# A change to a kernel

A Trainium2 kernel in raw Bass. Each change is traced through the code before it is run; then its result is given, and at the end why.

## The inputs

The reference program's inputs, by name, type and shape:

~~~text
x: float32 [4, 256, 128]
ctx_512: float32 [4, 256, 64]
L0_attn_in_w_cls: float32 [384, 128]
L0_attn_in_b_cls: float32 [384]
L0_attn_out_w_cls: float32 [128, 128]
L0_attn_out_b_cls: float32 [128]
L0_attn_in_w_loc: float32 [384, 128]
L0_attn_in_b_loc: float32 [384]
L0_attn_out_w_loc: float32 [128, 128]
L0_attn_out_b_loc: float32 [128]
L0_xattn_Wk: float32 [128, 128]
L0_xattn_bk: float32 [128]
L0_xattn_Wq: float32 [128, 128]
L0_xattn_bq: float32 [128]
L0_xattn_Wv: float32 [128, 128]
L0_xattn_bv: float32 [128]
L0_xattn_Wck: float32 [64, 128]
L0_xattn_bck: float32 [128]
L0_xattn_Wcq: float32 [128, 128]
L0_xattn_bcq: float32 [128]
L0_xattn_Wcv: float32 [64, 128]
L0_xattn_bcv: float32 [128]
L0_xattn_Wp: float32 [128, 128]
L0_xattn_bp: float32 [128]
L0_ffn_norm_weight: float32 [128]
L0_ffn_router_weight: float32 [16, 128]
L0_ffn_router_bias: float32 [16]
L0_ffn_fc1_weight: float32 [16, 512, 128]
L0_ffn_fc1_bias: float32 [16, 512]
L0_ffn_fc2_weight: float32 [16, 128, 512]
L0_ffn_fc2_bias: float32 [16, 128]
L1_attn_w_ln_z: float32 [128, 128]
L1_attn_b_ln_z: float32 [128]
L1_attn_w_dt: float32 [128, 128]
L1_attn_b_dt: float32 [128]
L1_attn_w_y: float32 [128, 128]
L1_attn_b_y: float32 [128]
L1_attn_w_yact: float32 [128, 128]
L1_attn_b_yact: float32 [128]
L1_attn_h0: float32 [128]
L1_attn_w_fc: float32 [512, 128]
L1_attn_b_fc: float32 [512]
L1_attn_w_fcact: float32 [512, 128]
L1_attn_b_fcact: float32 [512]
L1_attn_w_out: float32 [128, 512]
L1_attn_b_out: float32 [128]
L1_attn_g_sio: float32 [128]
L1_attn_g_ffn: float32 [128]
L1_xattn_Wq: float32 [128, 128]
L1_xattn_bq: float32 [128]
L1_xattn_Wk: float32 [64, 128]
L1_xattn_bk: float32 [128]
L1_xattn_Wv: float32 [64, 128]
L1_xattn_bv: float32 [128]
L1_xattn_Wo: float32 [128, 128]
L1_xattn_bo: float32 [128]
L1_ffn_Wr: float32 [128, 8]
L1_ffn_W1: float32 [8, 128, 192]
L1_ffn_W2: float32 [8, 192, 128]
L1_ffn_W3: float32 [8, 128, 192]
~~~

## The kernel

This version passes the check below. Parts that the changes do not touch are left out, as marked.

~~~python
import concourse.bass as bass
from concourse import mybir
from collections import namedtuple
from contextlib import ExitStack
F32 = mybir.dt.float32
BF16 = mybir.dt.bfloat16
U32 = mybir.dt.uint32
ALU = mybir.AluOpType
ACT = mybir.ActivationFunctionType
AX = mybir.AxisListType
BATCH, SEQ, D = 4, 256, 128
CTX_D = 64
HEADS, HD = 16, 8
WIN = 16
P = 128
TILES = BATCH * SEQ // P
# ... lines 17 to 19 left out
CAP = TOK // E0
PAIRS = E0 // 2
FT = F0 // P
# ... lines 23 to 29 left out
LN_EPS, MOE_EPS, RMS_EPS = 1e-5, 1e-5, 1e-6
# ... lines 31 to 60 left out
    def __init__(self, kind, b, name, qT, kvT, rows, w, cols, vrow, out=None, first=None):
        self.kind, self.b, self.name = kind, b, name
        self.qT, self.kvT, self.rows = qT, kvT, rows
        self.w, self.cols, self.vrow = w, cols, vrow
# ... lines 65 to 69 left out
def memory(nc, ctx):
# ... lines 71 to 76 left out
    m.dve_done, m.dve_count = ctx.enter_context(nc.semaphore("dve_done")), [0]
# ... lines 78 to 80 left out
    m.bank = [ctx.enter_context(nc.psum_tensor(f"bank{i}", [P, 512], F32)) for i in range(8)]
    m.w128 = sb("w128", [P, len(W128), D])
# ... lines 83 to 85 left out
    m.cols = sb("cols", [P, len(COLS)])
# ... lines 87 to 93 left out
    m.w_fc = sb("w_fc", [P, FF])
    m.w_act = sb("w_act", [P, FF])
# ... lines 96 to 104 left out
    m.ident = sb("ident", [P, P])
# ... lines 106 to 119 left out
    m.hid = sb("hid", [P, 2, 512])
    m.rden = sb("rden", [P, QT, HEADS])
    m.y = [sb(f"y{i}", [P, QT, D]) for i in range(2)]
    m.yT = sb("yT", [P, SEQ])
# ... lines 124 to 126 left out
    m.rstd = sb("rstd", [P, TILES])
    m.veps = sb("veps", [P, TILES])
# ... lines 129 to 131 left out
def col(m, name):
    return m.cols[:, COLS.index(name):COLS.index(name) + 1]
# ... lines 134 to 137 left out
def w128(m, name):
    return m.w128[:, W128.index(name), :]
# ... lines 140 to 149 left out
def chain(engine, sem, count=None):
    count = [0] if count is None else count
    def link(ins):
        count[0] += 1
        ins.then_inc(sem, 1)
        engine.wait_ge(sem, count[0])
    return link
class ClassToken:
    def __init__(self, nc, m, dram, ctx):
        self.nc, self.m, self.dram = nc, m, dram
        def sem(n):
            m.stage_sems.append(nc.alloc_semaphore("pre_" + n))
            return m.stage_sems[-1]
# ... lines 163 to 182 left out
    def sync(self, sp, slot):
        m, dram = self.m, self.dram
        if slot == 0:
            sp.dma_start(m.xT[0][:, :], dram["xT"]).then_inc(self.in_x, 16)
            sp.dma_start(m.w128[:, :, :], dram["w128"]).then_inc(self.in_w, 16)
            sp.dma_start(m.cols[:, HEAD_COLS:], dram["cols"][:, HEAD_COLS:]).then_inc(self.in_c, 16)
            by_head = dram["cols"].rearrange("(d g h) c -> g d h c", d=HD, g=2)
            for g in range(2):
                sp.dma_start(m.cols[P // 2 * g:P // 2 * (g + 1), 0:HEAD_COLS], by_head[g, :, :, 0:HEAD_COLS]).then_inc(self.in_c, 16)
# ... lines 192 to 197 left out
        if slot in S_LOADS:
# ... lines 199 to 204 left out
            if i == FC_PARTS:
                sp.dma_start(m.w_fc[:, :], dram["w_fcT"]).then_inc(m.mlp_loaded, 16)
            if i == FC_PARTS + 1:
                sp.dma_start(m.w_act[:, :], dram["w_actT"]).then_inc(m.mlp_loaded, 16)
# ... lines 209 to 259 left out
    def tensor(self, pe, slot):
        m, t, B = self.m, self.nc.tensor, self.m.bank
# ... lines 262 to 265 left out
        if slot == S_CLS[0]:
            t.matmul(B[3][:, 0:BATCH], w128(m, "cls_q"), m.xT[0][:, 0:TOK:SEQ], start=True, stop=True).then_inc(self.s_q, 1)
# ... lines 268 to 270 left out
            for i in range(TILES):
                t.matmul(B[2 + 3 * (i // 4)][:, (i % 4) * D:(i % 4 + 1) * D], m.xT[0][:, i * P:(i + 1) * P],
                         w128(m, "cls_v"), start=True, stop=True).then_inc(self.s_v, 1)
# ... lines 274 to 302 left out
    def scalar(self, act, slot):
        m, s, B = self.m, self.nc.scalar, self.m.bank
        link = chain(act, self.achain, self.act_count)
# ... lines 306 to 308 left out
        if slot == S_CLS[0] + 1:
            act.wait_ge(self.s_q, 1)
            link(s.activation(self.q4[:, :], B[3][:, 0:BATCH], ACT.Identity, bias=scol(m, "cls_q"), scale=SCALE))
            for c in range(2):
                act.wait_ge(self.s_k, c + 1)
                s.activation(self.kc[:, 512 * c:512 * c + 512], B[c][:, :], ACT.Identity,
                             bias=col(m, "cls_k")).then_inc(self.s_ke, 1)
        if slot == S_CLS[1] + 5:
            act.wait_ge(self.s_nm, 1)
            for b in range(BATCH):
                link(s.activation(self.pc[:, b, :], B[3 + b // 2][0:HEADS, (b % 2) * SEQ:(b % 2 + 1) * SEQ], ACT.Exp,
                                  bias=self.negm[:, b:b + 1], accum_out=self.den[:, b:b + 1]))
            s.copy(self.rd[:, :], self.den[:, :]).then_inc(self.s_ex, 1)
    def vector(self, dve, slot):
        m, v, B = self.m, self.nc.vector, self.m.bank
        link = chain(dve, m.dve_done, m.dve_count)
        if slot == 0:
# ... lines 326 to 328 left out
            for name in H128[0:2]:
                v.tensor_copy(half_dim_head(h128(m, name)), dim_half_head(w128(m, name))).then_inc(self.halves, 1)
        if slot == S_CLS[0] + 1:
            for name in H128[2:]:
                v.tensor_copy(half_dim_head(h128(m, name)), dim_half_head(w128(m, name))).then_inc(self.halves, 1)
            dve.wait_ge(self.const, 8)
            dve.wait_ge(self.achain, 2)
            v.tensor_tensor(self.qblk[:, :, :], self.hmask[:, :].unsqueeze(1).broadcast_to([P, BATCH, HEADS]),
                            self.q4[:, :].unsqueeze(2).broadcast_to([P, BATCH, HEADS]), ALU.mult).then_inc(self.s_qe, 1)
            dve.wait_ge(self.in_rows, 16)
            for c in range(2):
                dve.wait_ge(self.s_v, 4 * c + 4)
                v.tensor_tensor(self.vc[:, 4 * c:4 * c + 4, :], B[2 + 3 * c][:, :].rearrange("p (t e) -> p t e", e=D),
                                row(m, "cls_v").unsqueeze(1).broadcast_to([P, 4, D]), ALU.add).then_inc(self.s_ve, 1)
# ... lines 343 to 351 left out
        if slot == S_CLS[1] + 6:
            dve.wait_ge(self.s_ex, 1)
            link(v.reciprocal(self.negm[:, :], self.rd[:, :]))
            v.tensor_tensor(self.pc[:, :, :], self.pc[:, :, :], self.negm[:, :].unsqueeze(2).broadcast_to([HEADS, BATCH, SEQ]),
                            ALU.mult).then_inc(self.s_pn, 1)
# ... lines 357 to 359 left out
        if slot == S_CLS[3] + 1:
            dve.wait_ge(self.m1_full, self.m1_no["cls", 1] + 1)
            v.tensor_tensor(self.cx[:, :, :], B[7][:, 0:BATCH * HEADS].rearrange("p (b h) -> p b h", h=HEADS),
                            self.hmask[:, :].unsqueeze(1).broadcast_to([P, BATCH, HEADS]), ALU.mult).then_inc(self.m1_read, 1)
            dve.wait_ge(self.m1_read, self.m1_no["cls", 1] + 1)
            v.tensor_reduce(self.cc[:, :], self.cx[:, :, :], AX.X, ALU.add).then_inc(self.s_cxe, 1)
        if slot == S_CLS[4] + 1:
            dve.wait_ge(self.m1_full, self.m1_no["cls", 2] + 1)
            v.tensor_tensor(m.cls_z[:, :, :], B[7][0:1, :].rearrange("p (b d) -> p b d", d=D),
                            m.x[0][0:1, 0:TILES:QT, :], ALU.add).then_inc(self.m1_read, 1)
# ... lines 370 to 384 left out
F_GATED = 8
# ... lines 386 to 415 left out
def keep_warm(nc, m, bank, times):
    for _ in range(times):
        nc.tensor.matmul(bank[:, :], m.identb[:, :], m.causal_qk[:, 0:4, :], start=True, stop=True)
# ... lines 419 to 432 left out
def attention_pipeline(nc, m, jobs, tag, max_banks, side=None, then=None, cleared=False, fill=16, dve_first=False, tight=False):
# ... lines 434 to 443 left out
    B = m.bank
# ... lines 445 to 452 left out
    def kept_by(engine, n, heads=HEADS):
# ... lines 454 to 456 left out
    scaled = [n for n in outs if jobs[n].out["xT"] is None]
# ... lines 458 to 465 left out
    with ctx:
        def sem(n):
            m.stage_sems.append(nc.alloc_semaphore(tag + n))
            return m.stage_sems[-1]
# ... lines 470 to 540 left out
        def _(pool):
            g = nc.gpsimd
            two = [P, 2, SEQ]
            def splitting(n, step):
# ... lines 545 to 554 left out
                if step == 1:
                    g.tensor_copy(parts[:, 3:6:2, 0, :], parts[:, 0, 0:1, :].broadcast_to(two)).then_inc(split, 1)
                    g.tensor_copy(parts[:, 1:3, 1, :], parts[:, 0, 1:2, :].broadcast_to(two)).then_inc(split, 1)
# ... lines 558 to 566 left out
                if step == 5 and j.out:
# ... lines 568 to 570 left out
                    g.tensor_tensor(m.xres[:, t, :], j.out["x"][:, t, :],
                                    row(m, j.out["bias"]).unsqueeze(1).broadcast_to([P, QT, D]),
                                    ALU.add).then_inc(res_ready, 1)
# ... lines 574 to 593 left out
            for slot in range(slots):
# ... lines 595 to 606 left out
                if n is not None and jobs[n].out:
# ... lines 608 to 610 left out
                    if n in scaled:
                        scaled_variance(nc, m.veps[:, QT:2 * QT], m.mv[:, 0:QT, 1], MOE_EPS).then_inc(veps_ready, 1)
                    g.tensor_scalar(m.veps[:, 0:QT], m.mv[:, 0:QT, 1], LN_EPS, None, ALU.add).then_inc(veps_ready, 1)
                    pool.wait_ge(veps_ready, i + 1 + sum(k <= n for k in scaled))
# ... lines 615 to 620 left out
        def _(pe):
            t = nc.tensor
            for slot in range(slots):
# ... lines 624 to 742 left out
                for k in range(QT):
                    n, r = inside(slot, S_PV + k)
                    if n is not None and r % 4 == 0:
# ... lines 746 to 762 left out
                        for a, b in zip(cuts, cuts[1:]):
                            for i in range(4):
                                h = 4 * g + i
                                lo = (g // 2) * SEQ
                                ins = t.matmul(PV[n % len(PV)][32 * i:32 * i + 32, lo + a:lo + b],
                                               m.vaug[n % 4][:, k, h, :], m.prob[h % 8][:, o0 + a - q0:o0 + b - q0],
                                               start=(k == 0 and g % 2 == 0), stop=(k == 1 and g % 2 == 1),
                                               skip_group_check=True)
# ... lines 771 to 775 left out
        def _(act):
            s = nc.scalar
            for slot in range(slots):
# ... lines 779 to 781 left out
                if n is not None:
# ... lines 783 to 787 left out
                    s.activation(m.qk32[n % 2][:, SEQ:2 * SEQ], M0[:, SEQ:2 * SEQ], ACT.Identity,
                                 bias=j.cols[1]).then_inc(m0_read, 1)
# ... lines 790 to 796 left out
                if n is not None:
# ... lines 798 to 802 left out
                    s.sem_inc(nmT_in, 1)
                n = late(slot, YT, 1)
                if n is not None and jobs[n].out:
# ... lines 806 to 809 left out
                    s.copy(m.yT[:, :], M0[:, 0:SEQ]).then_inc(m0_read, 1)
                    act.wait_ge(m0_read, m0_no["yt", n] + 1)
                    s.sem_inc(yT_in, 1)
                n = late(slot, X1T, 1)
                if n is not None and n in x1ts:
# ... lines 815 to 818 left out
                    s.sem_inc(x1T_in, 1)
# ... lines 820 to 836 left out
        def _(dve):
            v = nc.vector
            link = chain(dve, m.dve_done, m.dve_count)
            def split_first():
# ... lines 841 to 845 left out
                v.tensor_copy(parts[:, 3:6:2, 0, :], parts[:, 0, 0:1, :].broadcast_to(two)).then_inc(split, 1)
                v.tensor_copy(parts[:, 1:3, 1, :], parts[:, 0, 1:2, :].broadcast_to(two)).then_inc(split, 1)
# ... lines 848 to 856 left out
            for slot in range(slots):
# ... lines 858 to 862 left out
                if n is not None:
# ... lines 864 to 875 left out
                    v.sem_inc(v_in, 1)
# ... lines 877 to 882 left out
                if n is not None:
# ... lines 884 to 898 left out
                    v.sem_inc(y_ready, 1)
                n = late(slot, OUT, 1)
                if n is not None and jobs[n].out:
# ... lines 902 to 906 left out
                    v.tensor_tensor(m.z[:, :, :], M1[:, 0:SEQ].rearrange("p (q d) -> p q d", q=QT),
                                    m.xres[:, ts, :], ALU.add).then_inc(m1_read, 1)
# ... lines 909 to 941 left out
                if n is not None and r < len(jobs[n].units):
# ... lines 943 to 947 left out
                    v.tensor_reduce(m.nmax[n % 2][:, qt, h0:h0 + nh],
                                    MX[c % NMX][:, 0:nh * (k1 - k0)].rearrange("p (h k) -> p h k", h=nh),
                                    AX.X, ALU.max, negate=True).then_inc(max_read, 1)
            if then:
                then.vector_on(dve)
def layer0_attention(nc, m, dram):
    with ExitStack() as ctx:
# ... lines 955 to 958 left out
        for b in range(BATCH):
            j = Job(LOCAL, b, "local", m.xT[0], m.xT[0], P, (h128(m, "loc_q"), h128(m, "loc_k"), w128(m, "loc_v")),
                    (scol(m, "loc_q"), col(m, "loc_k")), row(m, "loc_v"),
                    out=dict(w=w128(m, "loc_o"), bias="loc_o", x=m.x[0], y=m.x[1], xT=m.xT[1], cls=True, wait=None))
            j.out_of = None
            jobs.append(j)
        for b in range(BATCH):
# ... lines 966 to 969 left out
            j = Job(FULL, b, "cross", m.xT[1], m.ctxT, CTX_D, (h128(m, "cross_q"), h64(m, "cross_k"), w64(m, "cross_v")),
                    (scol(m, "cross_q"), col(m, "cross_k")), row(m, "cross_v"), first=True,
                    out=dict(w=w128(m, "self_o"), bias="self_o", x=m.x[1], y=m.x[2], xT=None, cls=False, wait=b + 1))
# ... lines 973 to 976 left out
def layer1_cross(nc, m, router, last_norm, top2):
    jobs = []
    for b in range(BATCH):
        j = Job(FULL, b, "enc", m.xT[1], m.ctxT, CTX_D, (h128(m, "enc_q"), h64(m, "enc_k"), w64(m, "enc_v")),
                (scol(m, "enc_q"), col(m, "enc_k")), row(m, "enc_v"),
                out=dict(w=w128(m, "enc_o"), bias="enc_o", x=m.x[1], y=m.x[2], xT=m.xT[0], cls=False, wait=None))
# ... lines 983 to 986 left out
def expert_choice(nc, m, dram, ctx, rec):
    part = Core()
    sem = lambda n: m.ctx.enter_context(nc.semaphore("moe_" + n))
    sb = lambda n, s, d=F32: ctx.enter_context(nc.sbuf_tensor("moe_" + n, s, d))
    B = m.bank
# ... lines 992 to 996 left out
    xn = a[:, 16384:17408].rearrange("p (t d) -> p t d", t=TILES)
    xnl = bf(17408, 1536).rearrange("p (l t d) -> p l t d", l=3, t=TILES)
    xeT = a[:, 18944:19968]
    xnT = m.xT[0]
# ... lines 1001 to 1020 left out
    gate = sb("gate", [P, TILES, E0])
# ... lines 1022 to 1035 left out
    hid = [m.hid[:, i, :].rearrange("p (a b c) -> p a b c", a=2, c=CAP) for i in range(2)]
# ... lines 1037 to 1051 left out
    x2, x3 = m.x[2], m.x[0]
# ... lines 1053 to 1083 left out
    def gpsimd(pool, slot):
        g = nc.gpsimd
        link = chain(pool, pchain, pool_count)
# ... lines 1087 to 1097 left out
        g.tensor_tensor(pmod[:, :], pmod[:, :], pm64[:, :], ALU.add).then_inc(const, 1)
# ... lines 1099 to 1106 left out
        g.sem_inc(const, 1)
# ... lines 1108 to 1119 left out
    def gpsimd_on(pool):
        g = nc.gpsimd
        link = chain(pool, pchain, pool_count)
# ... lines 1123 to 1132 left out
        for k in range(4):
# ... lines 1134 to 1136 left out
            g.tensor_tensor(m.rms[:, ts], m.veps[:, ts], m.eps[:, 0:1].broadcast_to([P, 2]), ALU.pow).then_inc(rms_ready, 1)
            pool.wait_ge(rms_ready, k + 1)
        rec.gpsimd_on(pool)
    def turned(bank, first, last, done):
        for i in range(first, last):
            ins = nc.tensor.transpose(bank[:, (i - first) * P:(i - first + 1) * P], m.x[1][:, i, :], m.ident[:, :])
        ins.then_inc(done, 1)
# ... lines 1144 to 1147 left out
    def tensor(pe, slot):
        t, M1 = nc.tensor, B[7]
        if slot == S_NORM_COL:
            pe.wait_ge(part.m1_read, part.m1_no["norm_col", 0])
            t.transpose(M1[:, 0:P], row(m, "moe_norm"), m.ident[:, :]).then_inc(part.m1_full, 1)
# ... lines 1153 to 1164 left out
    def tensor_on(pe):
# ... lines 1166 to 1172 left out
        for q in range(QT):
            t.transpose(B[4][:, q * P:(q + 1) * P], logits[:, q * P:(q + 1) * P], m.ident[:, :]).then_inc(lgT_mm, 1)
# ... lines 1175 to 1179 left out
        t.matmul(B[2][:, 1:2], of_expert[:, :], ranks[:, 0, SEQ - 1:SEQ], start=False, stop=True, skip_group_check=True).then_inc(count_mm, 1)
# ... lines 1181 to 1249 left out
    def scalar(act, slot):
# ... lines 1251 to 1259 left out
        for k, (at, sequences) in enumerate(S_ROUTED):
# ... lines 1261 to 1264 left out
    def scalar_on(act):
# ... lines 1266 to 1271 left out
        s.activation(gate[:, :, :], lgT[:, :, :], ACT.Exp).then_inc(ex_in, 1)
# ... lines 1273 to 1275 left out
        for r in range(PAIRS):
# ... lines 1277 to 1279 left out
            s.activation(hact[r % 2][:, :, :, :], hid[r % 2][:, :, :, :], ACT.Gelu).then_inc(h_act, 1)
# ... lines 1281 to 1287 left out
    def vector(dve, slot):
        v = nc.vector
        link = chain(dve, m.dve_done, m.dve_count)
# ... lines 1291 to 1297 left out
        for i, at in enumerate(S_MERGE):
            if slot == at:
                draw(link, three, pooled[:, 0:CAP], three, i)
    def vector_on(dve):
        v = nc.vector
        link = chain(dve, m.dve_done, m.dve_count)
# ... lines 1304 to 1307 left out
        v.sem_inc(gathered, 1)
        for i in range(CAP // 8):
            draw(link, pooled, highest, pooled, i)
            if i == CAP // 16 - 1:
                v.sem_inc(drawn, 1)
# ... lines 1313 to 1315 left out
        for k, op in enumerate((ALU.is_gt, ALU.is_equal)):
            link(v.tensor_scalar(compared[:, k, :], logits, fact[:, 0:1], None, op))
        for k in range(2):
            link(v.tensor_tensor_scan(ranks[:, k, :], ones[:, :], compared[:, k, :], 0.0, ALU.mult, ALU.add))
        v.sem_inc(counted, 1)
        dve.wait_ge(count_mm, 1)
        link(v.tensor_copy(fact[:, 1:3], B[2][:, 0:2]))
        for k in range(2):
            link(v.scalar_tensor_tensor(out=placed[:, k, :], in0=ranks[:, k, :], scalar=fact[:, 1 + k:2 + k], in1=compared[:, k, :],
                                        op0=ALU.add, op1=ALU.mult))
        link(v.tensor_scalar(kept, placed[:, 1, :], float(CAP), None, ALU.is_le))
        link(v.tensor_tensor(kept, kept, placed[:, 1, :], ALU.mult))
        v.tensor_tensor(posb[:, :], placed[:, 0, :], kept, ALU.add).then_inc(pos_ready, 1)
        dve.wait_ge(lgT_mm, QT)
        by_seq = lambda x: x.rearrange("p (q b e) -> p b q e", q=QT, b=BATCH)[:, :, :, 0:E0]
        by_tile = lambda x: x.rearrange("p (b q) e -> p b q e", b=BATCH)
        lt = by_seq(B[4][:, 0:QT * P])
        top = red[:, :].rearrange("p (b q) -> p b q", b=BATCH)
        link(v.tensor_reduce(top, lt, AX.X, ALU.max))
        v.tensor_tensor(by_tile(lgT[:, :, :]), lt, top.unsqueeze(3).broadcast_to([P, BATCH, QT, E0]), ALU.subtract).then_inc(lgT_in, 1)
        dve.wait_ge(posT_mm, QT)
        v.tensor_copy(by_tile(posT[:, :, :]), by_seq(B[5][:, 0:QT * P // 2].bitcast(BF16))).then_inc(posT_in, 1)
        dve.wait_ge(posT_in, 1)
        for i in range(TILES):
            v.tensor_tensor(onehot[:, i, :].rearrange("p (e s) -> p e s", e=E0),
                            iota_s[:, :].unsqueeze(1).broadcast_to([P, E0, CAP]),
                            posT[:, i, :].unsqueeze(2).broadcast_to([P, E0, CAP]), ALU.is_equal).then_inc(oh_ready, 1)
# ... lines 1343 to 1346 left out
        def bias_in(r):
# ... lines 1348 to 1350 left out
            v.tensor_tensor(hid[r % 2][:, :, :, :].rearrange("p o f c -> p (o f) c"),
                            B[r % 2][:, :].rearrange("p (g c) -> p g c", c=CAP),
                            b1[:, 2 * r:2 * r + 2, :].rearrange("p o f -> p (o f)").unsqueeze(2).broadcast_to([P, 2 * FT, CAP]),
                            ALU.add).then_inc(h_in, 1)
        def softmax():
            dve.wait_ge(ex_in, 1)
            link(v.tensor_reduce(red[:, :], gate[:, :, :], AX.X, ALU.add))
            link(v.reciprocal(inv[:, :], red[:, :]))
            link(v.tensor_tensor(gate[:, :, :], gate[:, :, :], inv[:, :].unsqueeze(2).broadcast_to([P, TILES, E0]), ALU.mult))
            link(v.tensor_scalar(pick[:, :, :], posT[:, :, :], 1.0, None, ALU.is_ge))
            link(v.tensor_tensor(gate[:, :, :], gate[:, :, :], pick[:, :, :], ALU.mult))
        def assigned():
            link(v.tensor_reduce(red[:, :], gate[:, :, :], AX.X, ALU.add))
            link(v.tensor_scalar(inv[:, :], red[:, :], 0.0, None, ALU.is_equal))
            link(v.tensor_tensor(red[:, :], red[:, :], inv[:, :], ALU.add))
            link(v.reciprocal(inv[:, :], red[:, :]))
            link(v.tensor_tensor(gate[:, :, :], gate[:, :, :], inv[:, :].unsqueeze(2).broadcast_to([P, TILES, E0]), ALU.mult))
        def gate_terms():
            link(v.tensor_copy(gl[:, :, 0, :], gate[:, :, :]))
            link(v.tensor_tensor(grem[:, :, :], gate[:, :, :], gl[:, :, 0, :], ALU.subtract))
            link(v.tensor_copy(gl[:, :, 1, :], grem[:, :, :]))
            v.tensor_tensor(gl[:, :, 2, :], grem[:, :, :], gl[:, :, 1, :], ALU.subtract).then_inc(gl_ready, 1)
        def slot_gates(r):
            dve.wait_ge(gs_mm, 1)
            for half in range(2):
                e = 2 * r + half
                part = B[6][64 * half:64 * half + 64, r * 3 * E0:(r + 1) * 3 * E0].rearrange("p (l e) -> p l e", l=3)
                ins = v.tensor_reduce(gslot[64 * half:64 * half + 64, r:r + 1], part[:, :, e], AX.X, ALU.add)
            ins.then_inc(gs_in, 1)
        def weighed(c):
# ... lines 1381 to 1383 left out
            link(v.tensor_tensor(part, B[4 + c][:, :].rearrange("p (r d) -> p r d", d=D), b2[:, 4 * c:4 * c + 4, :], ALU.add))
            link(v.tensor_tensor(part, part, gslot[:, 4 * c:4 * c + 4].unsqueeze(2).broadcast_to([P, 4, D]), ALU.mult))
# ... lines 1386 to 1415 left out
            dve.wait_ge(out_mm, 2 * k + 2)
            for i in (2 * k, 2 * k + 1):
                link(v.bn_stats(m.stats[:, i, :], out_rows(i)))
            for i in (2 * k, 2 * k + 1):
                ins = v.bn_aggr(m.mv[:, i, :], m.stats[:, i, :])
            ins.then_inc(var_ready, 1)
        def norm_out(k):
            dve.wait_ge(var_ready, k + 1)
            dve.wait_ge(rms_ready, k + 1)
            for i in (2 * k, 2 * k + 1):
                ins = v.tensor_scalar(m.x[1][:, i, :], out_rows(i), m.mv[:, i, 0:1], m.rms[:, i:i + 1], ALU.subtract, ALU.mult)
            if k % 2:
                ins.then_inc(rec.xn_ready, 1)
        spread_of(0)
        spread_of(1)
        norm_out(0)
        spread_of(2)
        norm_out(1)
        spread_of(3)
        norm_out(2)
        norm_out(3)
        rec.vector_on(dve)
    part.sync, part.gpsimd, part.tensor, part.scalar, part.vector = sync, gpsimd, tensor, scalar, vector
    part.sync_on, part.gpsimd_on, part.tensor_on, part.scalar_on, part.vector_on = sync_on, gpsimd_on, tensor_on, scalar_on, vector_on
    return part
def recurrence(nc, m, dram, ctx):
    part = Core()
    sem = lambda n: m.ctx.enter_context(nc.semaphore("rec_" + n))
    sb = lambda n, s, d=F32: ctx.enter_context(nc.sbuf_tensor("rec_" + n, s, d))
    B = m.bank
    a = m.arena
    x3, xr = m.x[0], m.x[2]
    xnT, xn = m.xT[0], m.x[1]
    zg, fg, og, sg, h, yT = [a[:, 8192 + 1024 * i:9216 + 1024 * i] for i in range(6)]
    hid = [a[:, 14336:16384].rearrange("p (f t) -> p f t", f=FT), a[:, 12288:14336].rearrange("p (f t) -> p f t", f=FT)]
    sq = [m.qk32[i][:, :].rearrange("p (t d) -> p t d", d=D) for i in range(2)]
    sil = [m.hid[:, i, :] for i in range(2)]
    ndt = sb("ndt", [P, 1])
    table = sb("table", [P, 1])
    ms_ready, rs_ready, xn_ready, tr_mm, tr_in = [sem(n) for n in ("ms_ready", "rs_ready", "xn_ready", "tr_mm", "tr_in")]
    p_mm, p_in, sg_in, neg, h_ready, y_mm, y_in, yt_mm = [sem(n) for n in (
        "p_mm", "p_in", "sg_in", "neg", "h_ready", "y_mm", "y_in", "yt_mm")]
    ffn_mm, s_in, hid_in, out_mm, var_ready, rstd_ready, zf = [sem(n) for n in (
# ... lines 1459 to 1469 stand in the diff
        g = nc.gpsimd
        def power(c, done, count):
            g.tensor_tensor(m.rstd[:, tiles(c)], m.veps[:, tiles(c)], m.eps[:, 0:1].broadcast_to([P, 4]), ALU.pow).then_inc(done, 1)
            pool.wait_ge(done, count)
        def rows_back():
            link = chain(pool, factors)
            link(g.tensor_scalar(m.rstd[:, :], m.mv[:, :, 1], LN_EPS, None, ALU.add))
            link(g.tensor_tensor(m.rstd[:, :], m.rstd[:, :], m.eps[:, 0:1].broadcast_to([P, TILES]), ALU.pow))
            link(g.tensor_tensor(m.rstd[:, :], m.rstd[:, :], m.veps[:, :], ALU.mult))
            link(g.tensor_tensor(m.rstd[:, :], m.rstd[:, :], m.rms[:, :], ALU.mult))
            for c in range(2):
                pool.wait_ge(xn_ready, c + 1)
                g.tensor_tensor(x3[:, tiles(c), :], xn[:, tiles(c), :], m.rstd[:, tiles(c)].unsqueeze(2).broadcast_to([P, 4, D]),
                                ALU.mult).then_inc(scaled_in, 1)
            pool.wait_ge(scaled_in, 2)
        rows_back()
        stack_rest(nc, m, rest, 0)
# ... lines 1487 to 1493 stand in the diff
        pool.wait_ge(var_ready, 1)
        power(0, rstd_ready, 1)
    def tensor_on(pe):
        t = nc.tensor
# ... lines 1498 to 1524 stand in the diff
                for f in range(FT):
# ... lines 1526 to 1546 stand in the diff
        unit(4)
        product_first()
        unit(5)
        unit(6)
        unit(7)
        pe.wait_ge(zf, 1)
        for i in range(4):
            ins = t.transpose(B[0][:, i * P:(i + 1) * P], m.x[1][:, i, :], m.ident[:, :])
        ins.then_inc(xt_mm, 1)
    def scalar_on(act):
# ... lines 1557 to 1584 stand in the diff
        for u in range(2, 2 * FT):
            silu(u)
        act.wait_ge(xt_mm, 1)
        s.copy(m.xT[1][:, cols(0)], B[0][:, :]).then_inc(xt_in, 1)
    def vector_on(dve):
        v = nc.vector
# ... lines 1591 to 1607 stand in the diff
        def gate(c):
            dve.wait_ge(sg_in, c + 1)
            link(v.scalar_tensor_tensor(out=sg[:, cols(c)], in0=B[4 + 3 * c][:, :], scalar=col(m, "yact"), in1=sg[:, cols(c)],
                                        op0=ALU.add, op1=ALU.mult))
        def gated(c):
# ... lines 1613 to 1630 stand in the diff
            link(v.tensor_tensor(xr[:, tiles(0), :], xr[:, tiles(0), :], by_tile(B[0][:, :]), ALU.add))
            for i in range(4):
                link(v.bn_stats(m.stats[:, i, :], xr[:, i, :]))
            for i in range(4):
                ins = v.bn_aggr(m.mv[:, i, :], m.stats[:, i, :])
            link(ins)
            v.tensor_scalar(m.veps[:, tiles(0)], m.mv[:, tiles(0), 1], LN_EPS, None, ALU.add).then_inc(var_ready, 1)
        def norm_first():
            dve.wait_ge(rstd_ready, 1)
# ... lines 1640 to 1655 stand in the diff
        hidden(0)
        residual(1)
        for u in range(1, FT + 1):
            hidden(u)
        spread_first()
        hidden(FT + 1)
        norm_first()
        for u in range(FT + 2, 2 * FT):
            hidden(u)
    part.sync_on, part.gpsimd_on, part.tensor_on, part.scalar_on, part.vector_on = sync_on, gpsimd_on, tensor_on, scalar_on, vector_on
    return part
class LastNorm:
    def __init__(self, nc, m, hid):
        self.nc, self.m, self.hid = nc, m, hid
        self.table = m.sb("late_table", [P, 1])
        sem = lambda n: m.ctx.enter_context(nc.semaphore("late_" + n))
        self.uses = [(S_NORMED, "normed", 0)]
        self.var_ready, self.rstd_ready, self.z_ready, self.out_mm, self.exp_in = [sem(n) for n in (
            "var_ready", "rstd_ready", "z_ready", "out_mm", "exp_in")]
    def sync(self, sp, slot):
        pass
    def gpsimd(self, pool, slot):
        m = self.m
        if slot == S_POWER:
            pool.wait_ge(self.var_ready, 1)
            self.nc.gpsimd.tensor_tensor(m.rstd[:, 4:TILES], m.veps[:, 4:TILES], m.eps[:, 0:1].broadcast_to([P, 4]),
                                                                                      ALU.pow).then_inc(self.rstd_ready, 1)
            pool.wait_ge(self.rstd_ready, 1)
            shift = m.rms[:, 4:TILES]
            self.nc.gpsimd.tensor_tensor(shift, m.mv[:, 4:TILES, 0], m.rstd[:, 4:TILES], ALU.mult).then_inc(self.rstd_ready, 1)
            pool.wait_ge(self.rstd_ready, 2)
            self.nc.gpsimd.tensor_scalar(shift, shift, -1.0, None, ALU.mult).then_inc(self.rstd_ready, 1)
            pool.wait_ge(self.rstd_ready, 3)
        if slot == S_NEEDED:
            pool.wait_ge(self.z_ready, 1)
    def tensor(self, pe, slot):
        m = self.m
        if slot == S_PRODUCT:
            for i in range(4):
                for f in range(FT):
                    ins = self.nc.tensor.matmul(m.bank[1][:, i * D:(i + 1) * D], self.hid[:, f, i * P:(i + 1) * P],
                                                m.w_out[:, f, :], start=(f == 0), stop=(f == FT - 1))
            ins.then_inc(self.out_mm, 1)
        if slot == S_MAX:
            pe.wait_ge(self.var_ready, 1)
        if slot == S_NORMED:
            pe.wait_ge(self.m1_read, self.m1_no["normed", 0])
            pe.wait_ge(self.z_ready, 1)
            for i in range(4):
                ins = self.nc.tensor.transpose(m.bank[7][:, i * P:(i + 1) * P], m.x[1][:, 4 + i, :], m.ident[:, :])
# ... lines 1706 to 1708 left out
    def scalar(self, act, slot):
        m = self.m
        if slot == S_SUMMED:
            self.nc.scalar.activation(self.table[:, :], m.eps[:, 0:1], ACT.Exp).then_inc(self.exp_in, 1)
        if slot == S_NORM:
            act.wait_ge(self.rstd_ready, 3)
            for i in range(4, TILES):
                ins = self.nc.scalar.activation(m.x[1][:, i, :], m.x[2][:, i, :], ACT.Identity, bias=m.rms[:, i:i + 1],
                                                scale=m.rstd[:, i:i + 1])
# ... lines 1718 to 1721 left out
    def vector(self, dve, slot):
        m, v = self.m, self.nc.vector
        link = chain(dve, m.dve_done, m.dve_count)
        xr, second = m.x[2], slice(4, TILES)
        if slot == S_SUMMED:
            dve.wait_ge(self.out_mm, 1)
            link(v.tensor_tensor(xr[:, second, :], xr[:, second, :], m.bank[1][:, :].rearrange("p (t d) -> p t d", d=D), ALU.add))
            for i in range(4, TILES):
                link(v.bn_stats(m.stats[:, i, :], xr[:, i, :]))
# ... lines 1731 to 1733 left out
            v.tensor_scalar(m.veps[:, second], m.mv[:, second, 1], LN_EPS, None, ALU.add).then_inc(self.var_ready, 1)
class Router:
    def __init__(self, nc, m, out, ctx):
        self.nc, self.m, self.out = nc, m, out
        sem = lambda n: m.ctx.enter_context(nc.semaphore("top_" + n))
        sb = lambda n, s, d=F32: ctx.enter_context(nc.sbuf_tensor("top_" + n, s, d))
        self.uses = [(slot, "lg", n) for n, slot in enumerate(S_LOGITS)] + [(S_COMB, "comb", 0)]
# ... lines 1741 to 1767 left out
    def gaps(self, link, c):
        v, ts = self.nc.vector, slice(4 * c, 4 * c + 4)
        link(v.tensor_copy(self.idxf[:, ts, :], self.idx[:, ts, 0:2]))
        v.tensor_tensor(self.w[:, ts, :], self.top[:, ts, 0:2], self.top[:, ts, 0:1].broadcast_to([P, 4, 2]),
# ... lines 1772 to 1776 left out
    def weights(self, dve, link, c):
# ... lines 1778 to 1780 left out
        link(v.tensor_reduce(den, w, AX.X, ALU.add))
        link(v.reciprocal(den, den))
        link(v.tensor_tensor(w, w, den.unsqueeze(2).broadcast_to([P, 4, 2]), ALU.mult))
    def combination(self, dve, link, c):
        v, ts = self.nc.vector, slice(4 * c, 4 * c + 4)
        dve.wait_ge(self.iot, 2)
        for k, t in enumerate((self.comb, self.comb2)):
            link(v.tensor_tensor(t[:, ts, :], self.iota_e[:, :].unsqueeze(1).broadcast_to([P, 4, E1]),
                                 self.idxf[:, ts, k:k + 1].broadcast_to([P, 4, E1]), ALU.is_equal))
            link(v.tensor_tensor(t[:, ts, :], t[:, ts, :], self.w[:, ts, k:k + 1].broadcast_to([P, 4, E1]), ALU.mult))
        v.tensor_tensor(self.comb[:, ts, :], self.comb[:, ts, :], self.comb2[:, ts, :], ALU.add).then_inc(self.combined, 1)
    def turn(self, pe, bank, c):
        pe.wait_ge(self.combined, c + 1)
        for i in range(4):
            ins = self.nc.tensor.transpose(bank[0:E1, i * P:(i + 1) * P], self.comb[:, 4 * c + i, :], self.m.ident[:, :])
        return ins
    def turned(self, bank, c):
        return self.nc.scalar.copy(self.combT[:, 512 * c:512 * c + 512], bank[0:E1, :])
# ... lines 1799 to 1832 left out
    def scalar(self, act, slot):
        if slot == S_WEIGHTS + 1:
            self.exponentials(act, 0)
        if slot == S_COMB + 1:
            act.wait_ge(self.m1_full, self.m1_no["comb", 0] + 1)
            self.turned(self.m.bank[7], 0).then_inc(self.m1_read, 1)
            act.wait_ge(self.m1_read, self.m1_no["comb", 0] + 1)
            self.nc.scalar.sem_inc(self.cT_in, 1)
    def vector(self, dve, slot):
        m, v = self.m, self.nc.vector
        link = chain(dve, m.dve_done, m.dve_count)
        for n, first in enumerate(S_LOGITS):
# ... lines 1845 to 1859 left out
class Top2:
    def __init__(self, nc, m, out, router):
        self.nc, self.m, self.out, self.router = nc, m, out, router
        sem = lambda n: m.ctx.enter_context(nc.semaphore("top_" + n))
        B, a = m.bank, m.arena
# ... lines 1865 to 1867 left out
        self.hid = [a[:, 16384 + 512 * i:16896 + 512 * i] for i in range(2)]
        self.sil = [a[:, 17408 + 512 * i:17920 + 512 * i] for i in range(2)]
        self.acc = ([B[4]] * 4, [B[5], B[5], B[6], B[6]])
        self.hg_mm, self.s_in, self.gs_in, self.hid_in, self.cT_mm, self.o_mm, self.pair_mm = [sem(n) for n in (
# ... lines 1872 to 1875 left out
        m, t, B = self.m, self.nc.tensor, self.m.bank
# ... lines 1877 to 1892 left out
    def project(self, pe, u):
        t, m = self.nc.tensor, self.m
        c, f = divmod(u, HT)
        pe.wait_ge(self.hid_in, u + 1)
# ... lines 1897 to 1907 left out
    def silu(self, act, u):
        act.wait_ge(self.hg_mm, u + 1)
        if u >= 2:
            act.wait_ge(self.hid_in, u - 1)
        self.nc.scalar.activation(self.sil[u % 2], self.m.bank[2 * (u % 2)][:, :], ACT.Silu).then_inc(self.s_in, 1)
    def gated(self, dve, u):
        v = self.nc.vector
        c, f = divmod(u, HT)
        dve.wait_ge(self.s_in, u + 1)
        v.tensor_tensor(self.sil[u % 2], self.m.bank[2 * (u % 2) + 1][:, :], self.sil[u % 2], ALU.mult).then_inc(self.gs_in, 1)
        dve.wait_ge(self.gs_in, u + 1)
        if f % 3 == 0:
            dve.wait_ge(self.router.spread[c][f // 3], 64)
        if u >= 2:
            dve.wait_ge(self.o_mm, u - 1)
        v.tensor_tensor(self.hid[u % 2], self.router.weighing[c][:, f, :], self.sil[u % 2], ALU.mult).then_inc(self.hid_in, 1)
# ... lines 1924 to 1962 left out
    def scalar_on(self, act):
        self.router.exponentials(act, 1)
        for u in range(len(S_UNITS) - 1, 2 * HT):
            self.silu(act, u)
            if u == U_TURN:
                act.wait_ge(self.cT_mm, 1)
                self.router.turned(self.m.bank[7], 1).then_inc(self.router.cT_in, 1)
    def vector_on(self, dve):
        m, v = self.m, self.nc.vector
        link = chain(dve, m.dve_done, m.dve_count)
        def spread_of(k):
# ... lines 1974 to 1983 left out
            v.tensor_scalar(m.veps[:, lo:hi], m.mv[:, lo:hi, 1], LN_EPS, None, ALU.add).then_inc(self.var_ready, 1)
# ... lines 1985 to 2011 left out
def kernel(**inputs):
# ... lines 2013 to 2030 left out
    cols = {"loc_q": heads_last(lb[0]), "loc_k": heads_last(lb[1]), "self_q": heads_last(a["L0_xattn_bq"]),
# ... lines 2032 to 2071 left out
~~~

## The check

Each version is built for the chip and then run in the instruction-level simulator with its race detector on. The run must end, and the outputs must be finite and agree with the reference within bounds. A version can fail by a data race, a semaphore race, a deadlock, NaN or inf, wrong values, a read of memory that it has not written, or a refusal by the build. The simulator fills memory that was never written with NaN and refuses most reads of bytes that still belong to an earlier tile. The race detector takes semaphore waits and drains, with what follows from them, as order. Queue order serves between TensorE's matmuls and transposes, except in the row-tile case below; on another engine it does not order a compute instruction's write after an earlier compute instruction's read, whatever the distance. It also counts as data races, when nothing orders them, two engines on one PSUM bank and 32-partition quadrant, reads included; two matmuls from different row tiles of one tiling mode into one bank and quadrant; and two Pool instructions in which different Q7 cores both read or both write the same 16 partitions, the cores being counted from each operand's start partition. A wait on an engine's compute instruction covers its earlier compute instructions. Most reads of SBUF or PSUM bytes last written under another tensor's name are refused, padding included.

## Change 1, to the kernel above

~~~diff
--- before.py
+++ after.py
@@ -1459,11 +1459,16 @@
         "ffn_mm", "s_in", "hid_in", "out_mm", "var_ready", "rstd_ready", "zf")]
     xt_mm, xt_in, rest, ones_in = sem("xt_mm"), sem("xt_in"), sem("rest"), sem("ones_in")
     scaled_in, factors, zeroed = sem("scaled_in"), sem("factors"), sem("zeroed")
+    squared, mean_in, xr_in = sem("squared"), sem("mean_in"), sem("xr_in")
     part.xn_ready, part.hid = xn_ready, hid
     def tiles(c):
         return slice(4 * c, 4 * c + 4)
     def cols(c):
         return slice(512 * c, 512 * c + 512)
+    def sums(c):
+        return B[2 + c]
+    def unit_banks(u):
+        return ((4, 5), (6, 7), (2, 1))[u % 3]
     def sync_on(sp):
         sp.dma_start(m.fcw[:, 0:4608], dram["last"]).then_inc(m.last_loaded, 16)
     def gpsimd_on(pool):
@@ -1487,7 +1492,9 @@
         g.memset(m.arena[:, 16384:20480], 0.0).then_inc(zeroed, 1)
         pool.wait_ge(zeroed, 1)
         for c in range(2):
-            pool.wait_ge(ms_ready, c + 1)
+            pool.wait_ge(squared, c + 1)
+            g.tensor_scalar(m.veps[:, tiles(c)], m.veps[:, tiles(c)], 1.0 / D, RMS_EPS, ALU.mult, ALU.add).then_inc(mean_in, 1)
+            pool.wait_ge(mean_in, c + 1)
             power(c, rs_ready, c + 1)
         stack_rest(nc, m, rest, 1)
         pool.wait_ge(rest, 2)
@@ -1498,27 +1505,29 @@
         def transposed(c, count):
             pe.wait_ge(xn_ready, count)
             for i in range(4):
-                ins = t.transpose(B[c][:, i * P:(i + 1) * P], xn[:, 4 * c + i, :], m.ident[:, :])
+                ins = t.transpose(B[c if count <= 2 else 0][:, i * P:(i + 1) * P], xn[:, 4 * c + i, :], m.ident[:, :])
             ins.then_inc(tr_mm, 1)
-        def projections(c):
-            pe.wait_ge(tr_in, c + 1)
-            for k, name in enumerate(("dt", "lnz", "yact")):
-                t.matmul(B[2 + 3 * c + k][:, :], w128(m, name), xnT[:, cols(c)], start=True, stop=True).then_inc(p_mm, 1)
+        def projection(c, k):
+            t.matmul(B[2 + 3 * c + k][:, :], w128(m, ("dt", "lnz", "yact")[k]), xnT[:, cols(c)], start=True, stop=True).then_inc(p_mm, 1)
+        def carried(c):
+            pe.wait_ge(scaled_in, c + 1)
+            t.matmul(sums(c)[:, :], m.ident[:, :], x3[:, tiles(c), :].rearrange("p t d -> p (t d)"), start=True, stop=False, skip_group_check=True)
         def mixed(c):
             pe.wait_ge(h_ready, 2 * c + 2)
             t.matmul(B[c][:, :], w128(m, "wy"), h[:, cols(c)], start=True, stop=True).then_inc(y_mm, 1)
         def gated_back(c):
             pe.wait_ge(y_in, c + 1)
             for i in range(4):
-                ins = t.transpose(B[c][:, i * P:(i + 1) * P], yT[:, 512 * c + i * P:512 * c + (i + 1) * P], m.ident[:, :])
+                ins = t.matmul(sums(c)[:, i * P:(i + 1) * P], yT[:, 512 * c + i * P:512 * c + (i + 1) * P], m.ident[:, :],
+                               start=False, stop=True, skip_group_check=True)
             ins.then_inc(yt_mm, 1)
         def unit(u):
             c, f = divmod(u, FT)
             if u >= 3:
                 pe.wait_ge(hid_in, u - 2)
-            k = 2 + 2 * (u % 3)
-            t.matmul(B[k][:, :], m.w_fc[:, f * P:(f + 1) * P], xnT[:, cols(c)], start=True, stop=True)
-            t.matmul(B[k + 1][:, :], m.w_act[:, f * P:(f + 1) * P], xnT[:, cols(c)], start=True, stop=True).then_inc(ffn_mm, 1)
+            fc, gate = unit_banks(u)
+            t.matmul(B[fc][:, :], m.w_fc[:, f * P:(f + 1) * P], xnT[:, cols(c)], start=True, stop=True)
+            t.matmul(B[gate][:, :], m.w_act[:, f * P:(f + 1) * P], xnT[:, cols(c)], start=True, stop=True).then_inc(ffn_mm, 1)
         def product_first():
             pe.wait_ge(hid_in, FT)
             for i in range(4):
@@ -1526,21 +1535,29 @@
                     ins = t.matmul(B[0][:, i * D:(i + 1) * D], hid[0][:, f, i * P:(i + 1) * P],
                                    m.w_out[:, f, :], start=(f == 0), stop=(f == FT - 1))
             ins.then_inc(out_mm, 1)
-        for c in range(2):
-            transposed(c, c + 1)
-        for c in range(2):
-            projections(c)
-        for c in range(2):
-            mixed(c)
-        for c in range(2):
-            gated_back(c)
-        keep_warm(nc, m, B[7], F_GATED)
+        transposed(0, 1)
+        pe.wait_ge(tr_in, 1)
+        for k in range(3):
+            projection(0, k)
+        transposed(1, 2)
+        pe.wait_ge(tr_in, 2)
+        projection(1, 0)
+        projection(1, 1)
+        mixed(0)
+        carried(0)
+        gated_back(0)
+        projection(1, 2)
+        carried(1)
+        mixed(1)
+        keep_warm(nc, m, B[4], F_GATED)
+        gated_back(1)
         pe.wait_ge(m.mlp_loaded, 48)
         transposed(0, 3)
         pe.wait_ge(tr_in, 3)
         unit(0)
         unit(1)
         transposed(1, 4)
+        pe.wait_ge(xr_in, 1)
         unit(2)
         unit(3)
         pe.wait_ge(tr_in, 4)
@@ -1557,28 +1574,41 @@
         s = nc.scalar
         def turned(c, g, count):
             act.wait_ge(tr_mm, count)
-            s.activation(xnT[:, cols(c)], B[c][:, :], ACT.Copy, scale=col(m, g)).then_inc(tr_in, 1)
-        def silu(u):
-            act.wait_ge(ffn_mm, u + 1)
-            if u >= 2:
-                act.wait_ge(hid_in, u - 1)
-            s.activation(sil[u % 2], B[3 + 2 * (u % 3)][:, :], ACT.Silu, bias=col(m, f"act{u % FT}")).then_inc(s_in, 1)
-        s.mul(ndt[:, :], col(m, "dt"), -1.0).then_inc(neg, 1)
-        act.wait_ge(neg, 1)
-        s.activation(table[:, :], ndt[:, :], ACT.Sigmoid).then_inc(neg, 1)
-        for c in range(2):
-            turned(c, "g_sio", c + 1)
-        for c in range(2):
+            s.activation(xnT[:, cols(c)], B[c if count <= 2 else 0][:, :], ACT.Copy, scale=col(m, g)).then_inc(tr_in, 1)
+        def gates(c):
             act.wait_ge(p_mm, 3 * c + 1)
             s.activation(og[:, cols(c)], B[2 + 3 * c][:, :], ACT.Sigmoid, bias=ndt[:, :], scale=-1.0)
             s.activation(fg[:, cols(c)], B[2 + 3 * c][:, :], ACT.Sigmoid, bias=col(m, "dt"))
             act.wait_ge(p_mm, 3 * c + 2)
             s.activation(zg[:, cols(c)], B[3 + 3 * c][:, :], ACT.Sigmoid, bias=col(m, "lnz")).then_inc(p_in, 1)
+        def out_gate(c):
             act.wait_ge(p_mm, 3 * c + 3)
             s.activation(sg[:, cols(c)], B[4 + 3 * c][:, :], ACT.Sigmoid, bias=col(m, "yact")).then_inc(sg_in, 1)
+        def squares(c):
+            act.wait_ge(yt_mm, c + 1)
+            for i in range(4):
+                ins = s.activation(sq[c][:, i, :], sums(c)[:, i * P:(i + 1) * P], ACT.Square,
+                                   accum_out=m.veps[:, 4 * c + i:4 * c + i + 1])
+            ins.then_inc(squared, 1)
+        def silu(u):
+            act.wait_ge(ffn_mm, u + 1)
+            if u >= 2:
+                act.wait_ge(hid_in, u - 1)
+            s.activation(sil[u % 2], B[unit_banks(u)[1]][:, :], ACT.Silu, bias=col(m, f"act{u % FT}")).then_inc(s_in, 1)
+        s.mul(ndt[:, :], col(m, "dt"), -1.0).then_inc(neg, 1)
+        act.wait_ge(neg, 1)
+        s.activation(table[:, :], ndt[:, :], ACT.Sigmoid).then_inc(neg, 1)
+        turned(0, "g_sio", 1)
+        gates(0)
+        out_gate(0)
+        turned(1, "g_sio", 2)
+        gates(1)
+        squares(0)
+        out_gate(1)
         act.wait_ge(neg, 2)
         s.activation(table[:, :], ndt[:, :], ACT.Silu).then_inc(neg, 1)
         turned(0, "g_ffn", 3)
+        squares(1)
         silu(0)
         silu(1)
         turned(1, "g_ffn", 4)
@@ -1591,17 +1621,14 @@
         link = chain(dve, m.dve_done, m.dve_count)
         def by_tile(t):
             return t.rearrange("p (t d) -> p t d", d=D)
-        def squares(x, c):
-            link(v.tensor_tensor(sq[c], x[:, tiles(c), :], x[:, tiles(c), :], ALU.mult))
-            link(v.tensor_reduce(m.veps[:, tiles(c)], sq[c], AX.X, ALU.add))
-            v.tensor_scalar(m.veps[:, tiles(c)], m.veps[:, tiles(c)], 1.0 / D, RMS_EPS, ALU.mult, ALU.add).then_inc(ms_ready, 1)
-        def scaled(x, c, count):
-            dve.wait_ge(rs_ready, count)
-            v.tensor_tensor(xn[:, tiles(c), :], x[:, tiles(c), :], m.rstd[:, tiles(c)].unsqueeze(2).broadcast_to([P, 4, D]),
+        def scaled(c):
+            dve.wait_ge(rs_ready, c + 1)
+            v.tensor_tensor(xn[:, tiles(c), :], by_tile(sums(c)[:, :]), m.rstd[:, tiles(c)].unsqueeze(2).broadcast_to([P, 4, D]),
                             ALU.mult).then_inc(xn_ready, 1)
-        def scans(c):
+        def added_gates(c):
             dve.wait_ge(p_in, c + 1)
             link(v.tensor_tensor(fg[:, cols(c)], fg[:, cols(c)], zg[:, cols(c)], ALU.mult))
+        def scans(c):
             for b in range(2 * c, 2 * c + 2):
                 sl = slice(b * SEQ, (b + 1) * SEQ)
                 v.tensor_tensor_scan(h[:, sl], og[:, sl], fg[:, sl], col(m, "h0"), ALU.mult, ALU.add).then_inc(h_ready, 1)
@@ -1613,18 +1640,16 @@
             dve.wait_ge(y_mm, c + 1)
             v.scalar_tensor_tensor(out=yT[:, cols(c)], in0=B[c][:, :], scalar=col(m, "wy"), in1=sg[:, cols(c)],
                                    op0=ALU.add, op1=ALU.mult).then_inc(y_in, 1)
-        def added(c):
-            dve.wait_ge(yt_mm, c + 1)
-            dve.wait_ge(scaled_in, c + 1)
-            link(v.tensor_tensor(xr[:, tiles(c), :], by_tile(B[c][:, :]), x3[:, tiles(c), :], ALU.add))
+        def doubled(c):
+            dve.wait_ge(squared, c + 1)
+            link(v.tensor_tensor(xr[:, tiles(c), :], by_tile(sums(c)[:, :]), x3[:, tiles(c), :], ALU.add))
         def residual(c):
-            link(v.tensor_tensor(xr[:, tiles(c), :], xr[:, tiles(c), :], x3[:, tiles(c), :], ALU.add))
             link(v.tensor_tensor(xr[:, tiles(c), :], xr[:, tiles(c), :],
                                  row(m, "mlp_out").unsqueeze(1).broadcast_to([P, 4, D]), ALU.add))
         def hidden(u):
             c, f = divmod(u, FT)
             dve.wait_ge(s_in, u + 1)
-            v.scalar_tensor_tensor(out=hid[c][:, f, :], in0=B[2 + 2 * (u % 3)][:, :],
+            v.scalar_tensor_tensor(out=hid[c][:, f, :], in0=B[unit_banks(u)[0]][:, :],
                                    scalar=col(m, f"fc{f}"), in1=sil[u % 2], op0=ALU.add, op1=ALU.mult).then_inc(hid_in, 1)
         def spread_first():
             dve.wait_ge(out_mm, 1)
@@ -1640,16 +1665,19 @@
             for i in range(4):
                 link(v.tensor_scalar(m.x[1][:, i, :], xr[:, i, :], m.mv[:, i, 0:1], m.rstd[:, i:i + 1], ALU.subtract, ALU.mult))
             v.sem_inc(zf, 1)
-        for c in range(2):
-            scans(c)
-            gate(c)
-        for c in range(2):
-            gated(c)
-        for c in range(2):
-            added(c)
-            squares(xr, c)
-        for c in range(2):
-            scaled(xr, c, c + 1)
+        added_gates(0)
+        scans(0)
+        gate(0)
+        gated(0)
+        added_gates(1)
+        scans(1)
+        gate(1)
+        gated(1)
+        doubled(0)
+        v.sem_inc(xr_in, 1)
+        scaled(0)
+        doubled(1)
+        scaled(1)
         residual(0)
         dve.wait_ge(zeroed, 1)
         value_ones(nc, m, ones_in)
~~~

### Trace

1. The diff, hunk by hunk.
- Names: semaphores `squared`, `mean_in`, `xr_in`; `sums(c)` is bank 2 or 3; `unit_banks` gives (4,5), (6,7), (2,1).
- Pool: `ms_ready` goes; Pool waits `squared`, scales `m.veps` in place, waits `mean_in`, then runs `power`.
- PE helpers: transposes with count 3 or 4 go to B[0]; `carried` adds x3 through the identity; `gated_back` accumulates into B[2]/B[3].
- PE order: chunks interleaved, keep_warm moved from B[7] to B[4], a wait on `xr_in` before unit(2).
- ACT: projections split into `gates`/`out_gate`; `squares` uses Square with accum_out.
- DVE: `added` becomes `doubled`; `scaled` reads PSUM; `residual` loses one x3 addition; new order.

2. Arithmetic. Before: xr = y + x3, RMS scaling from that, then + x3 + bias. After: `carried(c)` puts ident.T @ x3 = x3 in the bank. `gated_back` adds yT_block.T @ ident, tokens by features, which is y. `scaled` reads y + x3. `doubled` stores y + 2·x3, then `residual` adds the bias. The values are identical in meaning. The mean is sum/D + RMS_EPS, now formed on Pool from four accumulated columns per chunk. `sq[c]` is 512 columns of qk32, indexed [t, d]; the shapes match.

3. Accumulation bits. `carried(0)` writes all 512 columns of B[2] on 128 partitions with start=True, so bits clear and set. The four matmuls of 128 columns have start=False and add. No other matmul touches B[2] between `carried(0)` and `gated_back(0)`. For B[3], mixed(1) and keep_warm lie between, in B[1] and B[4]. The sums survive.

4. Is B[2] still being read when `carried(0)` writes it? ACT `gates(0)` reads B[2] twice and B[3] once, then p_in=1. DVE `added_gates(0)` waits p_in 1, its scans raise h_ready to 2, and PE waits 2 in `mixed(0)`. Both B[2] and, later, B[3] are therefore free. `mixed(0)` overwrites B[0], whose ACT read ended with tr_in 1. `mixed(1)` overwrites B[1], released by tr_in 2.

5. keep_warm writes B[4], read by ACT `out_gate(0)` and DVE `gate(0)`. PE passed y_in 1 in `gated_back(0)`; DVE raises that after the linked `gate(0)`, which waited sg_in 1. Unit(0) follows on the same PE queue in B[4], with B[5] released by p_in 2 through h_ready 4. Unit(1) uses B[6] (same release) and B[7], whose last reader `gate(1)` precedes y_in 2. Safe.

6. Unit(2) takes B[2] and B[1]. Readers of B[2]: ACT squares(0), DVE doubled(0), DVE scaled(0). xr_in covers the first two; xn_ready 3, waited in `transposed(0, 3)`, covers scaled(0). B[1] was last read by gated(1), before y_in 2. Unit(3) waits hid_in 1 for (4,5); unit(4) waits 2 for (6,7); unit(5) waits 3 for (2,1); unit(7) waits 5. No unit uses B[3], where scaled(1) may still read. ACT and DVE take the matching members of `unit_banks`.

7. B[0] late: transposed(0,3) after y_in 1; transposed(1,4) after tr_in 3; product_first after tr_in 4; final transposes after zf. Each previous reader is covered.

8. Deadlock question. PE: xn_ready 1, tr_in 1, p_mm 3, xn_ready 2, tr_in 2, p_mm 5, h_ready 2, y_mm 1, scaled_in 1, y_in 1, yt_mm 1, p_mm 6, scaled_in 2, h_ready 4, y_mm 2, y_in 2, yt_mm 2. ACT: gates(1) needs p_mm 5, squares(0) needs yt_mm 1, out_gate(1) needs p_mm 6; all are issued ahead of what PE then asks. DVE gate(1) needs sg_in 2, available after p_mm 6. Pool gives rs_ready 1 after squared 1, DVE gives xn_ready 3, PE gives tr_mm 3, ACT then runs squares(1), giving rs_ready 2 and xn_ready 4. No cycle is formed. hidden(0) comes after scaled(1), and unit(3), which needs it, is issued after transposed(1,4).

9. m.veps: Pool `rows_back` reads it in a linked instruction before scaled_in 1. ACT's accum_out writes follow yt_mm 1, after PE passed scaled_in 1. Pool reads after `squared`, attached to the fourth ACT instruction, which covers the earlier three. Its in-place write is waited by mean_in. spread_first rewrites veps after DVE has passed rs_ready 1. The removed ms_ready carried nothing else: Pool's xn reads were complete at scaled_in 2.

10. x3, xn, xnT. doubled reads x3 after squared, which follows PE's scaled_in wait. scaled(c) overwrites xn after the PE transposes (tr_mm, ACT, p_in or y_mm chain) and Pool's read (scaled_in 2, then rs_ready). turned(0,3) rewrites xnT cols(0) after tr_mm 3, past all chunk 0 projections. hid[1] overlays h and yT; hidden(4) comes after PE's reads of both, through ffn_mm and s_in.

11. The removed order at entry. Projections of chunk 0 formerly followed transposed(1), so they followed xn_ready 2. Now B[2], B[3], B[4] are written after xn_ready 1 and tr_in 1 only. xn_ready 1 comes with norm_out(1); DVE then still runs spread_of(3), norm_out(2), norm_out(3), which read `out_rows(4..7)`. `bn_stats` directly after `out_mm` shows that these rows are matmul output, hence PSUM. If tiles 4 to 7 lay in B[2] to B[4], PE and DVE would meet in one bank unordered. The banks behind `out_rows` are left out, so this stays open. A placement in B[6]/B[7] would be safe, since projection(1, ·) waits tr_in 2.

12. The arena writes of gates(0), from column 8192, also come earlier. PE's expert matmuls precede on its own queue and p_mm covers them. DVE's printed norm_out instructions read PSUM, m.mv and m.rms, not the arena. Pool's `rows_back` reads xn and small columns. No clash appears in printed lines.

13. Legality. fp32 identity matmul with 512 moving columns fills one bank. Pool's new tensor_scalar touches SBUF only. DVE scaled and doubled have one PSUM tensor input. ACT Square from PSUM to SBUF is allowed; fp32 throughout. LastNorm's later use of bank 1 belongs to the next attention stage; the stage boundary is not printed.

14. Weighing. Every printed dependency closes: values, accumulation, bank reuse and waits. The riskiest new access is projection(0, ·) into B[2] to B[4] after only xn_ready 1, a possible bank race against norm_out(2)/(3), whose bank lines are missing. For the sums themselves, `pe.wait_ge(h_ready, 2 * c + 2)` closes the reuse of B[2]. The forecast is a pass, with a data race as the main alternative.

Verdict before the run: it passes the check (chance of passing: 62 in 100).

### Result

The version passed the check. It also gave the right result on a Trainium2 chip.

## Why change 1 passed

A near version failed with a data race:

~~~text
PsumBankConflict: PSUM bank conflict (core 0): Activation READ(bank3) and the earlier DVE READ(bank3) both use PSUM bank 3, partitions 0-31, and nothing orders them: the earlier instruction is DVE instruction #581 and engine Activation is only synchronized with DVE instructions through #580.
Prior Instruction I-5948 : DVE TensorTensor wait:S[rec_yt_mm]>=2 out=[dt.float32@x2_set+512:[[1024, 128], [1, 512]]] in=[dt.float32@bank3_set:[[512, 128], [1, 512]], dt.float32@x0_set+512:[[1024, 128], [1, 512]]] op=AluOpType.add  update:S[dve_done]++1
[cut]
~~~

From that version to this one:

~~~diff
--- before.py
+++ after.py
@@ -1642,5 +1642,5 @@
                                    op0=ALU.add, op1=ALU.mult).then_inc(y_in, 1)
         def doubled(c):
-            dve.wait_ge(yt_mm, c + 1)
+            dve.wait_ge(squared, c + 1)
             link(v.tensor_tensor(xr[:, tiles(c), :], by_tile(sums(c)[:, :]), x3[:, tiles(c), :], ALU.add))
         def residual(c):
~~~

The easiest place to break is the shared accumulator bank. ACT `squares(c)` reads `sums(c)`, B[2] or B[3], and DVE `doubled(c)` reads the same bank. Both need only `yt_mm` for their data, but the check counts two engines reading one bank and quadrant as a race; the Trainium skill's PSUM page also says that ScalarE and VectorE reads there collide. `dve.wait_ge(squared, c + 1)` keeps them apart, since `squared` is raised by the last of ACT's four reads. `scaled(c)` follows through `rs_ready`, which Pool raises only after `squared`.

The near version waited `yt_mm` in `doubled`. Its message names that instruction: DVE TensorTensor with `rec_yt_mm>=2`, inputs bank3 and x0, against an Activation READ of bank3, likely in `squares(1)`, whose own wait is also `yt_mm` 2. Nothing orders the two.

Chunk 0 is ordered even there. ACT issues `squares(0)` before `out_gate(1)`, and DVE passes `gate(1)`, which waits `sg_in` 2, before `doubled(0)`. Chunk 1 has no such detour, so the changed wait alone protects it. Whether the near version harms a chip was not run; the skill page reports error 1004 and wrong data when such reads overlap.

The trace in hindsight. The forecast was right. The deciding hazard was only grazed. Step 10 says "doubled reads x3 after squared", and uses that order for x3, not for the bank. Step 6 lists ACT `squares(0)` and DVE `doubled(0)` as readers of B[2], but tests them only against the PE write of unit(2), not against each other. Step 14 therefore named another access as the riskiest. Recounted and correct: `unit_banks`, the `hid_in` waits 1, 2, 3 and 5, the PE semaphore order in step 8, and the overlay of `h` and `yT` by `hid[1]`. Step 11 rested on the left-out `out_rows`, and step 12 partly on the same lines; the pass settles both doubts for the checker.

To carry over. When a change lets two engines read one PSUM accumulator, check that one engine's reads wait for the other's, not only for the matmul, and check each loop trip separately, because a neighbouring wait may order one chunk and not the next.
